# A change to a kernel

A Trainium2 kernel in Tile for eight cores. Each change is traced through the code before it is run; then its result is given, and at the end why.

## The inputs

From the reference program:

~~~python
kernel_name = 'mk_seq_preln_d1_jaxref_r8_961147'
_drawn_inputs = setup_float32
def setup_float32(seed: int=0):
    np.random.seed(seed)
    _w = jnp.asarray
    def _L0_attn_setup():
        import jax, jax.numpy as jnp
        import numpy as np
        import math
        B, S, DM = (1, 256, 512)
        H, HKV, HD = (32, 8, 128)
        EPS = 1e-06
        NEG_INF = -1e+30
        def _alibi_slopes(n_heads: int) -> np.ndarray:
            start = 2 ** (-2 ** (-(math.log2(n_heads) - 3)))
            return np.array([start * start ** i for i in range(n_heads)], dtype=np.float32)
        def _rmsnorm(t, w):
            tf = t.astype(jnp.float32)
            inv = jax.lax.rsqrt(jnp.mean(tf * tf, axis=-1, keepdims=True) + EPS)
            return (tf * inv * w).astype(t.dtype)
        key = jax.random.key(0)
        ks = jax.random.split(key, 5)
        std = 0.02
        return {'x': jax.random.normal(ks[0], (B, S, DM), dtype=jnp.float32), 'Wq': jax.random.normal(ks[1], (H * HD, DM), dtype=jnp.float32) * std, 'Wk': jax.random.normal(ks[2], (HKV * HD, DM), dtype=jnp.float32) * std, 'Wv': jax.random.normal(ks[3], (HKV * HD, DM), dtype=jnp.float32) * std, 'Wo': jax.random.normal(ks[4], (H * HD, DM), dtype=jnp.float32).T * (std / math.sqrt(2 * 32)), 'q_norm_w': jnp.ones((HD,), dtype=jnp.float32), 'k_norm_w': jnp.ones((HD,), dtype=jnp.float32)}
    _L0_attn_in = _L0_attn_setup()
    def _L0_ffn_setup():
        import jax, jax.numpy as jnp
        import numpy as np
        ALPHA = 32
        R = 16
        SCALING = ALPHA / R
        key = jax.random.key(0)
        k1, k2, k3, k4 = jax.random.split(key, 4)
        B_, S, D = (4, 256, 512)
        H, r, O = (8, R, 512)
        x = jax.random.normal(k1, (B_, S, D), dtype=jnp.float32)
        A = jax.random.normal(k2, (H, r, D), dtype=jnp.float32) * 0.02
        Bm = jax.random.normal(k3, (H, O, r), dtype=jnp.float32) * 0.02
        Wr = jax.random.normal(k4, (H, D), dtype=jnp.float32) * 0.02
        br = jnp.zeros((H,), dtype=jnp.float32)
        return {'x': x, 'A': A, 'B': Bm, 'Wr': Wr, 'br': br}
    _L0_ffn_in = _L0_ffn_setup()
    _d = {'L0_attn_x': _L0_attn_in['x'], 'L0_attn_Wq': _L0_attn_in['Wq'], 'L0_attn_Wk': _L0_attn_in['Wk'], 'L0_attn_Wv': _L0_attn_in['Wv'], 'L0_attn_Wo': _L0_attn_in['Wo'], 'L0_attn_q_norm_w': _L0_attn_in['q_norm_w'], 'L0_attn_k_norm_w': _L0_attn_in['k_norm_w'], 'L0_ffn_A': _L0_ffn_in['A'], 'L0_ffn_B': _L0_ffn_in['B'], 'L0_ffn_Wr': _L0_ffn_in['Wr'], 'L0_ffn_br': _L0_ffn_in['br']}
    _x0 = _d['L0_attn_x']
    _d['L0_attn_x'] = jax.random.normal(jax.random.fold_in(jax.random.key(0), 1), (2, 1024, 512), dtype=_x0.dtype)
    del _x0
    return _d
def setup_float32(seed=0):
    import zlib
    import numpy as np
    out = dict(_drawn_inputs(seed))
    spreads = {'L0_attn_q_norm_w': (1.0, 0.6), 'L0_attn_k_norm_w': (1.0, 0.6), 'L0_ffn_br': (0.0, 0.1)}
    factors = {'L0_attn_Wq': 3.269, 'L0_attn_Wk': 3.268}
    for name, (base, spread) in spreads.items():
        noise = np.random.default_rng([zlib.crc32(name.encode()), seed]).standard_normal(out[name].shape)
        drawn = base * np.exp(spread * noise) if base else spread * noise
        out[name] = jnp.asarray(drawn.astype(out[name].dtype))
    for name, factor in factors.items():
        out[name] = (out[name] * factor).astype(out[name].dtype)
    return out
def setup_inputs():
    return {k: jnp.asarray(v).astype(jnp.bfloat16) for k, v in setup_float32(0).items()}
~~~

## The kernel

This version passes the check below.

~~~python
import math
import numpy as np
from concourse import mybir
import concourse.bass as bass
from concourse.kernels.custom_comms.mesh import (
    tile_mesh_allgather_device,
    tile_mesh_reducescatter_device,
)
A = mybir.AluOpType
ET = mybir.EngineType
F = mybir.ActivationFunctionType
AX = mybir.AxisListType
BF = mybir.dt.bfloat16
F32 = mybir.dt.float32
GROUPS = [list(range(8))]
ALL = ("core_a", "core_b", "hbm")
B, S, D, HD, NH = 2, 1024, 512, 128, 4
CSHIFT = 8.0
NBINS = 44
PIECES = [(0, 0, 8), (1, 5, 3), (1, 2, 3), (1, 0, 2)]
UNITS = [(0, [h]) for h in range(NH)]
UNITS += [(1, [0, 1]), (1, [2, 3]), (2, [0, 1]), (2, [2, 3]), (3, [0, 1, 2, 3])]
TH = 12
def input_shard_spec():
    return {
        "L0_attn_Wq": (ALL, None),
        "L0_attn_Wk": (ALL, None),
        "L0_attn_Wv": (ALL, None),
        "L0_attn_Wo": (None, ALL),
    }
def _slopes():
    start = 2 ** (-2 ** (-(math.log2(32) - 3)))
    return np.array([start * start**i for i in range(32)], dtype=np.float32)
def merge(*streams):
    items = []
    for k, st in enumerate(streams):
        for i, f in enumerate(st):
            items.append(((i + 0.5) / len(st), k, i, f))
    for _, _, _, f in sorted(items, key=lambda t: t[:3]):
        f()
def kernel(tc, ins, outs):
    nc = tc.nc
    x, out = ins["L0_attn_x"], outs[0]
    V, SC, PE, GP = nc.vector, nc.scalar, nc.tensor, nc.gpsimd
    negsl = np.ascontiguousarray(
        np.broadcast_to(-_slopes().reshape(8, 1, NH), (8, 128, NH)).astype(np.float32)
    )
    sl_dram = nc.inline_tensor(negsl, name="neg_slopes")
    id_dram = nc.inline_tensor(np.eye(128, dtype=np.float32), name="ident_f32")
    with (
        tc.sbuf_pool(name="const", bufs=1) as cp,
        tc.sbuf_pool(name="big", bufs=1) as big,
        tc.psum_pool(name="ps", bufs=1) as pp,
        tc.sbuf_pool(name="wk", bufs=2) as wk,
        tc.sbuf_pool(name="fin", bufs=2) as fin,
    ):
        xT = big.tile([128, 4, 2048], BF, name="xT")
        wT = big.tile([128, 4, 768], BF, name="wT")
        wTc = big.tile([128, 4, 768], BF, name="wTc")
        woT = big.tile([128, NH, D], BF, name="woT")
        qkT = [big.tile([128, 5, S], BF, name=f"qkT{b}") for b in range(B)]
        vext = [big.tile([128, 8, 130], BF, name=f"vext{b}") for b in range(B)]
        aT = [big.tile([128, NH, S], BF, name=f"aT{b}") for b in range(B)]
        dec = [big.tile([128, S], BF, name=f"dec{h}") for h in range(NH)]
        def one(shape, dt, name):
            return pp.tile(shape, dt, name=name, tag="one", bufs=4)
        SC.preload_act_table_set("natural_log_exp_and_others")
        xf = x[:, :, :].rearrange("b s d -> (b s) d")
        def load_x(t):
            nc.sync.dma_start_transpose(
                out=xT[:, :, t * 256 : (t + 1) * 256], in_=xf[t * 256 : (t + 1) * 256, :]
            )
        nc.sync.dma_start_transpose(out=wT[:, :, 0:512], in_=ins["L0_attn_Wq"][:, :])
        load_x(0)
        nc.sync.dma_start_transpose(out=wT[:, :, 512:640], in_=ins["L0_attn_Wk"][:, :])
        nc.sync.dma_start_transpose(out=wT[:, :, 640:768], in_=ins["L0_attn_Wv"][:, :])
        for t in range(1, 8):
            load_x(t)
        delta = cp.tile([128, S], F32, name="delta")
        GP.iota(delta[:], pattern=[[1, S]], base=0, channel_multiplier=-1, allow_small_or_imprecise_dtypes=True)
        GP.tensor_scalar_max(out=delta[:, 0:128], in0=delta[:, 0:128], scalar1=0.0)
        pid = nc.gpsimd.partition_id()
        pid_sp = nc.sync.partition_id()
        nsl = cp.tile([128, NH], F32, name="nsl")
        GP.dma_start(out=nsl[:], in_=sl_dram[bass.ds(pid, 1), :, :].rearrange("o p h -> (o p) h"))
        ident_f = cp.tile([128, 128], F32, name="ident_f")
        nsl_e = cp.tile([128, NH], F32, name="nsl_e")
        V.tensor_scalar(out=nsl_e[:], in0=nsl[:], scalar1=128e-6 / math.sqrt(128.0), scalar2=None, op0=A.mult)
        SC.dma_start(out=ident_f[:], in_=id_dram[:, :])
        wqk = cp.tile([128, 2, 128], BF, name="wqk")
        SC.dma_start(out=wqk[:, 0, :], in_=ins["L0_attn_q_norm_w"][:].unsqueeze(0).to_broadcast([128, 128]))
        SC.dma_start(out=wqk[:, 1, :], in_=ins["L0_attn_k_norm_w"][:].unsqueeze(0).to_broadcast([128, 128]))
        ident = cp.tile([128, 128], BF, name="ident")
        V.tensor_copy(ident[:], ident_f[:])
        meanm = cp.tile([128, 128], BF, name="meanm")
        V.memset(meanm[:], 1.0 / 512)
        ones = cp.tile([128, 1], BF, name="ones")
        V.memset(ones[:], 1.0 / 512)
        wq_w = cp.tile([128, 128], BF, name="wq_w")
        V.tensor_tensor(out=wq_w[:], in0=wqk[:, 0, :], in1=wqk[:, 1, :], op=A.mult)
        for b in range(B):
            GP.memset(vext[b][:, :, 128:130], 1.0)
        eps5 = cp.tile([128, 1], F32, name="eps5")
        V.memset(eps5[:], 1e-5)
        cbias = cp.tile([128, 1], F32, name="cbias")
        V.memset(cbias[:], CSHIFT)
        def decay(h):
            SC.activation(dec[h][:], delta[:], F.Exp, bias=cbias[:], scale=nsl[:, h : h + 1])
            GP.affine_select(
                out=dec[h][:, 0:128], in_=dec[h][:, 0:128], pattern=[[1, 128]],
                compare_op=A.is_ge, fill=0.0, base=0, channel_multiplier=-1,
            )
        awT = cp.tile([128, 4, 136], BF, name="awT")
        bT = cp.tile([128, D], BF, name="bT")
        xoT = [cp.tile([128, 4, 16 * p[2]], BF, name=f"xoT{k}") for k, p in enumerate(PIECES)]
        vare = cp.tile([128, 16], F32, name="vare")
        rstd = cp.tile([128, 16], F32, name="rstd")
        EXS = math.sqrt(128.0) / 128e-6
        NT = 64 + NBINS + 1
        chk = cp.tile([128, NT], F32, name="chk")
        rls, acc = chk[:, 0:64], chk[:, 64 : 64 + NBINS]
        V.memset(acc, 1.0)
        lim = cp.tile([128, NT], F32, name="lim")
        V.memset(lim[:, 0:64], math.exp(10.0 - CSHIFT))
        V.memset(lim[:, 64 : 64 + NBINS], math.exp(62.0 + CSHIFT))
        V.memset(lim[:, 64 + NBINS : NT], math.exp(13.0))
        ones_f = cp.tile([128, 128], F32, name="ones_f")
        V.memset(ones_f[:], 1.0)
        bin_no = [0]
        def center(lo, hi):
            mp = one([128, 512], F32, "mean_ps")
            for c in range(4):
                PE.matmul(mp[:, 0 : hi - lo], lhsT=meanm[:], rhs=wT[:, c, lo:hi], start=c == 0, stop=c == 3)
            mb = wk.tile([128, 512], BF, name="mb")
            SC.activation(mb[:, 0 : hi - lo], mp[:, 0 : hi - lo], F.Copy)
            for c in range(4):
                V.tensor_tensor(out=wTc[:, c, lo:hi], in0=wT[:, c, lo:hi], in1=mb[:, 0 : hi - lo], op=A.subtract)
        xsq = {}
        def squares(eng, lo, hi, cs=range(4)):
            if lo not in xsq:
                xsq[lo] = wk.tile([128, 4, (hi - lo) * 128], BF, name="xsq", bufs=3)
            c0, c1 = cs[0], cs[-1] + 1
            xg = xT[:, c0:c1, lo * 128 : hi * 128]
            if eng is SC:
                SC.activation(xsq[lo][:, c0:c1, :], xg, F.Square)
            else:
                eng.tensor_tensor(out=xsq[lo][:, c0:c1, :], in0=xg, in1=xg, op=A.mult)
        def stats_mm(lo, hi, st):
            n = hi - lo
            for t in range(n):
                tok = slice((lo + t) * 128, (lo + t + 1) * 128)
                for c in range(4):
                    PE.matmul(st[:, t : t + 1], lhsT=xT[:, c, tok], rhs=ones[:], start=c == 0, stop=c == 3)
                for c in range(4):
                    PE.matmul(
                        st[:, n + t : n + t + 1], lhsT=xsq[lo][:, c, t * 128 : (t + 1) * 128], rhs=ones[:], start=c == 0, stop=c == 3
                    )
        def stats_post(lo, hi, st):
            n = hi - lo
            m2 = wk.tile([128, 4], F32, name="m2")
            SC.activation(m2[:, 0:n], st[:, 0:n], F.Square)
            V.scalar_tensor_tensor(out=vare[:, lo:hi], in0=st[:, n : 2 * n], scalar=1e-5, in1=m2[:, 0:n], op0=A.add, op1=A.subtract)
            lnv = wk.tile([128, 4], F32, name="lnv")
            SC.activation(lnv[:, 0:n], vare[:, lo:hi], F.Ln)
            SC.activation(rstd[:, lo:hi], lnv[:, 0:n], F.Exp, scale=-0.5)
        def qkv_ps(T):
            if T % 2 == 0 and T < TH:
                ps = pp.tile([128, S], F32, name="qkv_ps", tag="sp", bufs=2)
                return ps[:, 0:512], ps[:, 512:768], ps[:, 0:640], ps[:, 768:800]
            return one([128, 512], F32, "pq")[:], one([128, 256], F32, "pk")[:], None, None
        def qkv_mm(T, ps, lo, hi):
            for c in range(4):
                PE.matmul(ps, lhsT=xT[:, c, T * 128 : (T + 1) * 128], rhs=wTc[:, c, lo:hi], start=c == 0, stop=c == 3)
        def qkv(T):
            ps = qkv_ps(T)
            qkv_mm(T, ps[0], 0, 512)
            qkv_mm(T, ps[1], 512, 768)
            return ps
        tiles = {}
        def qkv_square(T):
            pq, pk, pqk, _ = tiles[T]
            sq = wk.tile([128, 5, 128], BF, name="sq", bufs=3)
            if pqk is not None:
                SC.activation(sq[:].rearrange("p h d -> p (h d)"), pqk, F.Square)
            else:
                SC.activation(sq[:, 0:4, :], pq.rearrange("p (h d) -> p h d", h=4), F.Square)
                SC.activation(sq[:, 4, :], pk[:, 0:128], F.Square)
            return sq
        def qkv_v(T):
            SC.activation(vext[T // 8][:, T % 8, 0:128], tiles[T][1][:, 128:256], F.Copy, scale=rstd[:, T : T + 1])
        def qkv_sum(sq):
            sh = wk.tile([128, 5, 64], BF, name="sh", bufs=3)
            V.tensor_tensor(out=sh[:], in0=sq[:, :, 0:64], in1=sq[:, :, 64:128], op=A.add)
            ss = wk.tile([128, 5], F32, name="ss", bufs=3)
            V.tensor_reduce(out=ss[:], in_=sh[:], axis=AX.X, op=A.add)
            return ss
        rr = {}
        def qkv_r(T, ss):
            r = wk.tile([128, 5], F32, name="r", bufs=3)
            SC.activation(r[:], ss[:], F.Ln, bias=vare[:, T : T + 1], scale=1.0 / 128e-6)
            SC.activation(r[:], r[:], F.Exp, scale=-0.5)
            rr[T] = r
        def qkv_norm(T):
            b, bt = T // 8, T % 8
            pq, pk, pqk, _ = tiles[T]
            r = rr[T]
            qkn = wk.tile([128, 640], BF, name="qkn", bufs=4)
            n, src = (4, pq) if pqk is None else (5, pqk)
            V.tensor_tensor(
                out=qkn[:, 0 : n * 128].rearrange("p (h d) -> p h d", h=n), in0=src.rearrange("p (h d) -> p h d", h=n),
                in1=r[:, 0:n].unsqueeze(2).to_broadcast([128, n, 128]), op=A.mult,
            )
            if pqk is None:
                SC.activation(qkn[:, 512:640], pk[:, 0:128], F.Copy, scale=r[:, 4:5])
            GP.tensor_tensor(out=qkn[:, 512:640], in0=qkn[:, 512:640], in1=wq_w[:], op=A.mult)
            nc.sync.dma_start_transpose(out=qkT[b][:, :, bt * 128 : (bt + 1) * 128], in_=qkn[:])
        xo = []
        a_nat = cp.tile([128, D], BF, name="a_nat")
        wr_nat = cp.tile([8, D], BF, name="wr_nat")
        b_nat = cp.tile([128, 4, 8, 16], BF, name="b_nat")
        br_t = cp.tile([128, 8], BF, name="br_t")
        def late_loads():
            nc.sync.dma_start_transpose(out=woT[:], in_=ins["L0_attn_Wo"][:, :])
            nc.sync.dma_start(out=a_nat[:], in_=ins["L0_ffn_A"][:, :, :].rearrange("h r d -> (h r) d"))
            nc.sync.dma_start(out=wr_nat[:], in_=ins["L0_ffn_Wr"][:, :])
            for c in range(4):
                nc.sync.dma_start(
                    out=b_nat[:, c],
                    in_=ins["L0_ffn_B"][:, c * 128 : (c + 1) * 128, :].rearrange("h o r -> o h r"),
                )
            nc.sync.dma_start(out=br_t[:], in_=ins["L0_ffn_br"][:].unsqueeze(0).to_broadcast([128, 8]))
            for k, (b, f0, nf) in enumerate(PIECES):
                src = x[b, f0 * 128 : (f0 + nf) * 128, :].rearrange("(f s p) d -> s p f d", s=8, p=16)
                xo_k = cp.tile([16 * nf, D], BF, name=f"xo{k}")
                nc.sync.dma_start(out=xo_k[:], in_=src[bass.ds(pid_sp, 1), :, :, :].rearrange("o p f d -> (o p) f d"))
                xo.append(xo_k)
        def ffn_center():
            am = wk.tile([128, 2], F32, name="am", bufs=1)
            V.tensor_reduce(out=am[:, 0:1], in_=a_nat[:], axis=AX.X, op=A.add)
            V.tensor_reduce(out=am[0:8, 1:2], in_=wr_nat[:], axis=AX.X, op=A.add)
            V.tensor_scalar(out=am[:, 0:1], in0=am[:, 0:1], scalar1=1.0 / 512, scalar2=None, op0=A.mult)
            V.tensor_scalar(out=am[0:8, 1:2], in0=am[0:8, 1:2], scalar1=1.0 / 512, scalar2=None, op0=A.mult)
            V.tensor_scalar(out=a_nat[:], in0=a_nat[:], scalar1=am[:, 0:1], scalar2=None, op0=A.subtract)
            V.tensor_scalar(out=wr_nat[:], in0=wr_nat[:], scalar1=am[0:8, 1:2], scalar2=None, op0=A.subtract)
        def ffn_prep():
            tp = one([128, 4, 136], BF, "tp")
            for c in range(4):
                PE.transpose(tp[:, c, 0:128], a_nat[:, c * 128 : (c + 1) * 128], ident[:])
                PE.transpose(tp[:, c, 128:136], wr_nat[:, c * 128 : (c + 1) * 128], ident[0:8, 0:8])
            V.tensor_copy(awT[:], tp[:])
            tp = one([128, 512], BF, "tp")
            for c in range(4):
                PE.transpose(tp[:, c * 128 : (c + 1) * 128], b_nat[:, c].rearrange("p h r -> p (h r)"), ident[:])
            V.tensor_copy(bT[:], tp[:])
            for k, p in enumerate(PIECES):
                M = 16 * p[2]
                tp = one([128, 4, M], BF, "tp")
                for c in range(4):
                    PE.transpose(tp[:, c, :], xo[k][:, c * 128 : (c + 1) * 128], ident[0:M, 0:M])
                V.tensor_copy(xoT[k][:], tp[:])
        def bins_of(units):
            bins = []
            for u in sorted(units, key=lambda u: (-u[2], u[0], u[1])):
                for bn in bins:
                    if sum(v[2] for v in bn) + u[2] <= S:
                        bn.append(u)
                        break
                else:
                    bins.append([u])
            return bins
        def att_scores(k, hs, P):
            b, f0, nf = PIECES[k]
            ilo, ihi = f0 * 128, (f0 + nf) * 128
            units = [(h, jb, ihi - max(ilo, 128 * jb)) for h in hs for jb in range(f0 + nf)]
            def do(gi, bn):
                sp = pp.tile([128, S], F32, name="sp", tag="sp", bufs=2)
                off = 0
                pos = []
                for h, jb, n in bn:
                    pos.append(off)
                    done = 0
                    while done < n:
                        w = min(n - done, 512 - (off + done) % 512)
                        PE.matmul(
                            sp[:, off + done : off + done + w],
                            lhsT=qkT[b][:, 4, jb * 128 : (jb + 1) * 128],
                            rhs=qkT[b][:, h, ihi - n + done : ihi - n + done + w],
                            start=True, stop=True,
                        )
                        done += w
                    off += n
                e = wk.tile([128, S], BF, name="e", bufs=3)
                nb = bin_no[0]
                bin_no[0] += 1
                SC.activation(e[:, 0:off], sp[:, 0:off], F.Exp, scale=EXS, accum_out=acc[:, nb : nb + 1])
                pt = wk.tile([128, S], BF, name=f"pt{gi}")
                for (h, jb, n), o in zip(bn, pos):
                    x0 = ihi - n - 128 * jb
                    V.tensor_tensor(out=pt[:, o : o + n], in0=e[:, o : o + n], in1=dec[h][:, x0 : x0 + n], op=A.mult)
                    P[h, jb] = (pt, o, ihi - n)
            return [lambda gi=gi, bn=bn: do(gi, bn) for gi, bn in enumerate(bins_of(units))]
        def att_values(k, hs, P):
            b, f0, nf = PIECES[k]
            res = []
            on = {}
            def grp(h, u0):
                if u0 == f0:
                    on[h] = wk.tile([128, 8, 128], BF, name="on")
                ibs = list(range(u0, min(u0 + 3, f0 + nf)))
                pv = one([128, 3, 129], F32, "pv")
                for u, ib in enumerate(ibs):
                    for jb in range(ib + 1):
                        pt, o, i0 = P[h, jb]
                        c0 = o + ib * 128 - i0
                        PE.matmul(pv[:, u, :], lhsT=pt[:, c0 : c0 + 128], rhs=vext[b][:, jb, 0:129], start=jb == 0, stop=jb == ib)
                n = len(ibs)
                rl = rls[:, (b * 4 + h) * 8 + u0 : (b * 4 + h) * 8 + u0 + n]
                V.reciprocal(rl, pv[:, 0:n, 128])
                V.tensor_tensor(
                    out=on[h][:, u0 - f0 : u0 - f0 + n, :], in0=pv[:, 0:n, 0:128],
                    in1=rl.unsqueeze(2).to_broadcast([128, n, 128]), op=A.mult,
                )
            def tr(h):
                tp = one([128, S], BF, "tpa")
                for f in range(nf):
                    PE.transpose(tp[:, f * 128 : (f + 1) * 128], on[h][:, f, :], ident[:])
                dst = aT[b][:, h, f0 * 128 : (f0 + nf) * 128]
                if b == 0:
                    V.tensor_copy(dst, tp[:, 0 : nf * 128])
                else:
                    SC.activation(dst, tp[:, 0 : nf * 128], F.Copy)
            for i, h in enumerate(hs):
                for u0 in range(f0, f0 + nf, 3):
                    res.append(lambda h=h, u0=u0: grp(h, u0))
            return res, [lambda h=h: tr(h) for h in hs]
        parts, reds = {}, {}
        part3 = cp.tile([128, PIECES[3][2], D + 2], BF, name="part3")
        V.memset(part3[:, :, D : D + 2], 0.0)
        def proj(k):
            b, f0, nf = PIECES[k]
            def do(f):
                if f == 0:
                    parts[k] = part3 if k == 3 else fin.tile([128, nf, D], BF, name="part")
                wp = one([128, D], F32, "wp")
                for h in range(NH):
                    PE.matmul(wp[:], lhsT=aT[b][:, h, (f0 + f) * 128 : (f0 + f + 1) * 128], rhs=woT[:, h, :], start=h == 0, stop=h == 3)
                if f % 2 == 0:
                    SC.activation(parts[k][:, f, 0:D], wp[:], F.Copy)
                else:
                    V.tensor_copy(parts[k][:, f, 0:D], wp[:])
            def rs():
                reds[k] = fin.tile([16 * nf, D + 2 if k == 3 else D], BF, name=f"red{k // 3}")
                tile_mesh_reducescatter_device(
                    tc, reds[k][:], parts[k][:], "R (S p) f n -> S (p f) n", replica_groups=GROUPS, op=A.add
                )
            return [lambda f=f: do(f) for f in range(nf)] + [rs]
        st = {}
        def ffn_a(k):
            M = 16 * PIECES[k][2]
            red = reds[k]
            tp = one([128, 4, M], BF, "tpf")
            for c in range(4):
                PE.transpose(tp[:, c, :], red[:, c * 128 : (c + 1) * 128], ident[0:M, 0:M])
            rT = fin.tile([128, 4, M], BF, name="rT")
            V.tensor_copy(rT[:], tp[:])
            x1 = fin.tile([M, D], F32, name="x1")
            V.tensor_tensor(out=x1[:], in0=red[:, 0:D], in1=xo[k][:], op=A.add)
            bs = fin.tile([M, 6], F32, name="bs")
            V.bn_stats(out=bs[:], in_=x1[:])
            mv = fin.tile([M, 2], F32, name="mv")
            V.bn_aggr(out=mv[:], in_=bs[:])
            rs = fin.tile([M, 1], F32, name="rs")
            SC.activation(rs[:], mv[:, 1:2], F.Ln, bias=eps5[0:M, :])
            SC.activation(rs[:], rs[:], F.Exp, scale=-0.5)
            st[k] = (rT, rs)
        def ffn_b(k):
            M = 16 * PIECES[k][2]
            rT, rs = st[k]
            lp = one([M, 136], F32, "lp")
            for n_, t_ in enumerate((xoT[k], rT)):
                for c in range(4):
                    PE.matmul(lp[:], lhsT=t_[:, c, :], rhs=awT[:, c, :], start=n_ + c == 0, stop=n_ == 1 and c == 3)
            lg = fin.tile([M, 8], F32, name="lg")
            V.scalar_tensor_tensor(out=lg[:], in0=lp[:, 128:136], scalar=rs[:], in1=br_t[0:M, :], op0=A.mult, op1=A.add)
            nm = fin.tile([M, 1], F32, name="nm")
            V.tensor_reduce(out=nm[:], in_=lg[:], axis=AX.X, op=A.max, negate=True)
            es = fin.tile([M, 8], F32, name="es")
            sm = fin.tile([M, 1], F32, name="sme")
            SC.activation(es[:], lg[:], F.Exp, bias=nm[:], accum_out=sm[:])
            rc = fin.tile([M, 1], F32, name="rc")
            V.reciprocal(rc[:], sm[:])
            V.tensor_scalar(out=rc[:], in0=rc[:], scalar1=rs[:], scalar2=16.0, op0=A.mult, op1=A.mult)
            lo = fin.tile([M, 8, 16], BF, name="lo")
            V.scalar_tensor_tensor(
                out=lo[:], in0=lp[:, 0:128].rearrange("p (h r) -> p h r", h=8), scalar=rc[:],
                in1=es[:].unsqueeze(2).to_broadcast([M, 8, 16]), op0=A.mult, op1=A.mult,
            )
            st[k] = lo
        def ffn_c(k):
            M = 16 * PIECES[k][2]
            lo = st[k]
            tp2 = one([128, M], BF, "tpl")
            PE.transpose(tp2[:], lo[:].rearrange("p h r -> p (h r)"), ident[0:M, 0:M])
            loT = fin.tile([128, M], BF, name="loT")
            V.tensor_copy(loT[:], tp2[:])
            st[k] = loT
        def ffn_d(k):
            b, f0, nf = PIECES[k]
            M = 16 * nf
            loT = st[k]
            fp = one([M, D], F32, "fp")
            PE.matmul(fp[:], lhsT=ident[0:M, 0:M], rhs=xo[k][:], start=True, stop=False)
            PE.matmul(fp[:], lhsT=ident[0:M, 0:M], rhs=reds[k][:, 0:D], start=False, stop=False)
            PE.matmul(fp[:], lhsT=loT[:], rhs=bT[:], start=False, stop=True)
            y = fin.tile([M, D], BF, name="y")
            SC.activation(y[:], fp[:], F.Copy)
            ev = fin.tile([M, 8, D], BF, name="ev")
            tile_mesh_allgather_device(tc, ev[:], y[:], "R P F -> S P R F", replica_groups=GROUPS)
            dst = out[b, f0 * 128 : (f0 + nf) * 128, :].rearrange("(f s p) d -> p f s d", s=8, p=16)
            nc.sync.dma_start(out=dst, in_=ev[:])
        def guard():
            nt = NT + 64
            ok = wk.tile([128, nt], F32, name="ok", bufs=1)
            V.tensor_tensor(out=ok[:, 0:NT], in0=chk[:], in1=lim[:], op=A.is_le)
            V.tensor_scalar(out=ok[:, NT:nt], in0=rls, scalar1=math.exp(-75.0), scalar2=None, op0=A.is_ge)
            okc = wk.tile([128, 1], F32, name="okc", bufs=1)
            V.tensor_reduce(out=okc[:], in_=ok[:], axis=AX.X, op=A.add)
            cnt = one([128, 1], F32, "okp")
            PE.matmul(cnt[:], lhsT=ones_f[:], rhs=okc[:], start=True, stop=True)
            V.tensor_scalar(
                out=part3[:, 0, D : D + 2], in0=cnt[:].to_broadcast([128, 2]), scalar1=128.0 * nt - 0.5, scalar2=None, op0=A.is_lt
            )
        def read_guard():
            fi = fin.tile([1, 1], mybir.dt.int32, name="fi", bufs=1)
            V.tensor_scalar(out=fi[:], in0=reds[3][0:1, D : D + 1], scalar1=1.0, scalar2=None, op0=A.min)
            return fi
        def slow_tile(b, T, hs=range(NH)):
            n = (T + 1) * 128
            GP.iota(delta[:, 0:n], pattern=[[-1, n]], base=T * 128, channel_multiplier=1, allow_small_or_imprecise_dtypes=True)
            for h in hs:
                sp = pp.tile([128, S], F32, name="sp", tag="sp", bufs=2)
                for lo in range(0, n, 512):
                    hi = min(lo + 512, n)
                    PE.matmul(sp[:, lo:hi], lhsT=qkT[b][:, h, T * 128 : n], rhs=qkT[b][:, 4, lo:hi], start=True, stop=True)
                z = wk.tile([128, S], F32, name="z", tag="xsq", bufs=3)
                V.scalar_tensor_tensor(out=z[:, 0:n], in0=delta[:, 0:n], scalar=nsl_e[:, h : h + 1], in1=sp[:, 0:n], op0=A.mult, op1=A.add)
                GP.affine_select(
                    out=z[:, n - 128 : n], in_=z[:, n - 128 : n], pattern=[[-1, 128]],
                    compare_op=A.is_ge, fill=-1e30, base=0, channel_multiplier=1,
                )
                nm = wk.tile([128, 1], F32, name="nmx")
                V.tensor_reduce(out=nm[:], in_=z[:, 0:n], axis=AX.X, op=A.max, negate=True)
                V.tensor_scalar(out=nm[:], in0=nm[:], scalar1=EXS, scalar2=None, op0=A.mult)
                p = wk.tile([128, S], BF, name="p", tag="e", bufs=3)
                SC.activation(p[:, 0:n], z[:, 0:n], F.Exp, bias=nm[:], scale=EXS)
                tp = one([128, S], BF, "tps")
                for j in range(T + 1):
                    PE.transpose(tp[:, j * 128 : (j + 1) * 128], p[:, j * 128 : (j + 1) * 128], ident[:])
                pT = wk.tile([128, S], BF, name="pT", tag="pt0", bufs=2)
                V.tensor_copy(pT[:, 0:n], tp[:, 0:n])
                pv = one([128, 129], F32, "pvs")
                for j in range(T + 1):
                    PE.matmul(pv[:], lhsT=pT[:, j * 128 : (j + 1) * 128], rhs=vext[b][:, j, 0:129], start=j == 0, stop=j == T)
                on = wk.tile([128, 128], BF, name="ons", tag="on", bufs=2)
                rl = wk.tile([128, 1], F32, name="rlx")
                V.reciprocal(rl[:], pv[:, 128:129])
                V.tensor_scalar(out=on[:], in0=pv[:, 0:128], scalar1=rl[:], scalar2=None, op0=A.mult)
                tq = one([128, 128], BF, "tqs")
                PE.transpose(tq[:], on[:], ident[:])
                V.tensor_copy(aT[b][:, h, T * 128 : n], tq[:])
        def ffn(k):
            return [lambda f=f: f(k) for f in (ffn_a, ffn_b, ffn_c, ffn_d)]
        with tc.manual_schedule(engines={ET.PE, ET.Activation, ET.DVE, ET.Pool, ET.SP}):
            center(0, 512)
            tiles[0], tiles[1] = qkv_ps(0), qkv_ps(1)
            squares(V, 0, 2)
            decay(0)
            qkv_mm(0, tiles[0][0], 0, 512)
            decay(1)
            decay(2)
            center(512, 768)
            decay(3)
            stats_mm(0, 2, tiles[0][3])
            qkv_mm(1, tiles[1][0], 0, 512)
            junk = wk.tile([128, 4, 128], BF, name="junk", tag="mb", bufs=2)
            SC.activation(junk[:], wTc[:, :, 640:768], F.Square, accum_out=chk[:, 64 + NBINS : NT])
            qkv_mm(0, tiles[0][1], 512, 768)
            stats_post(0, 2, tiles[0][3])
            qkv_mm(1, tiles[1][1], 512, 768)
            sqs = [qkv_square(0)]
            qkv_v(0)
            squares(V, 2, 4)
            for c in range(4):
                squares(GP, 4, 8, [c])
            sss = [qkv_sum(sqs[0])]
            def step(T):
                if T >= 2:
                    tiles[T] = qkv(T)
                if T == 2:
                    stats_mm(2, 4, tiles[T][3])
                if T == 4:
                    stats_mm(4, 8, tiles[T][3])
                if T in (6, 10):
                    stats_mm(T + 2, T + 6, tiles[T][3])
                sqs.append(qkv_square(T))
                if T == 2:
                    stats_post(2, 4, tiles[T][3])
                if T == 4:
                    stats_post(4, 8, tiles[T][3])
                if T in (6, 10):
                    stats_post(T + 2, T + 6, tiles[T][3])
                if T < 9:
                    squares(GP, 8 if T < 5 else 12, 12 if T < 5 else 16, [(T - 1) % 4])
                qkv_r(T - 1, sss[T - 1])
                sss.append(qkv_sum(sqs[T]))
                qkv_norm(T - 1)
                qkv_v(T)
            for T in range(1, TH):
                step(T)
            Ps = [{} for _ in UNITS]
            first = att_scores(UNITS[0][0], UNITS[0][1], Ps[0])
            merge([lambda T=T: step(T) for T in range(TH, 16)], first)
            qkv_r(15, sss[15])
            qkv_norm(15)
            late_loads()
        with tc.manual_schedule(engines={ET.PE}):
            units = UNITS
            fills = {
                1: [ffn_center, ffn_prep],
                4: proj(0),
                6: proj(1) + ffn(0)[0:2],
                7: ffn(0)[2:4],
                8: proj(2) + ffn(1)[0:2],
            }
            for n, (k, hs) in enumerate(units):
                vals, trs = att_values(k, hs, Ps[n])
                nxt = att_scores(units[n + 1][0], units[n + 1][1], Ps[n + 1]) if n + 1 < len(units) else []
                merge(vals + trs, nxt, fills.get(n, []))
            p3 = proj(3)
            for f in p3[:-1] + [guard, p3[-1]]:
                f()
            for f in ffn(1)[2:4]:
                f()
            a2, a3 = ffn(2), ffn(3)
            for f in (a2[0], a2[1], a2[2], a2[3], a3[0], a3[1], a3[2], a3[3]):
                f()
                if f is a3[0]:
                    fi = read_guard()
            assert bin_no[0] <= NBINS
            unsafe = nc.values_load(fi[0:1, 0:1], min_val=0, max_val=1)
            with tc.If(unsafe != 0, preferred_fallthrough_block=False):
                for b in range(B):
                    for T in range(8):
                        slow_tile(b, T)
                V.memset(part3[:, :, D : D + 2], 0.0)
                for k in range(len(PIECES)):
                    for f in proj(k) + ffn(k):
                        f()
~~~

## The check

Each version is built for the chip and then run in the instruction-level simulator with its race detector on. The run must end, and the outputs must be finite and agree with the reference within bounds. A version can fail by a data race, a semaphore race, a deadlock, NaN or inf, wrong values, a read of memory that it has not written, or a refusal by the build. The simulator fills memory that was never written with NaN and refuses most reads of bytes that still belong to an earlier tile. Tile gives a tile its slot at its first write; tiles of one tag take their slots in the order in which the code first writes them, while other ready work may be reordered; a deadlock over slots is found when the kernel is built. The race detector takes semaphore waits and drains, with what follows from them, as order. Queue order serves between TensorE's matmuls and transposes, except in the row-tile case below; on another engine it does not order a compute instruction's write after an earlier compute instruction's read, whatever the distance. It also counts as data races, when nothing orders them, two engines on one PSUM bank and 32-partition quadrant, reads included; two matmuls from different row tiles of one tiling mode into one bank and quadrant; and two Pool instructions in which different Q7 cores both read or both write the same 16 partitions, the cores being counted from each operand's start partition. A wait on an engine's compute instruction covers its earlier compute instructions. Most reads of SBUF or PSUM bytes last written under another tensor's name are refused, padding included.

## Change 1, to the kernel above

~~~diff
--- before.py
+++ after.py
@@ -18,6 +18,10 @@
 CSHIFT = 8.0
 NBINS = 44
 PIECES = [(0, 0, 8), (1, 5, 3), (1, 2, 3), (1, 0, 2)]
+FFN = [[0], [1], [3, 2]]
+ROW = {0: 0, 1: 0, 3: 0, 2: 16 * PIECES[3][2]}
+ROWS = [sum(16 * PIECES[k][2] for k in ks) for ks in FFN]
+OF = {k: g for g, ks in enumerate(FFN) for k in ks}
 UNITS = [(0, [h]) for h in range(NH)]
 UNITS += [(1, [0, 1]), (1, [2, 3]), (2, [0, 1]), (2, [2, 3]), (3, [0, 1, 2, 3])]
 TH = 12
@@ -31,11 +35,12 @@
 def _slopes():
     start = 2 ** (-2 ** (-(math.log2(32) - 3)))
     return np.array([start * start**i for i in range(32)], dtype=np.float32)
-def merge(*streams):
+def merge(*streams, lead=0.0):
     items = []
     for k, st in enumerate(streams):
+        lo = lead if k == len(streams) - 1 else 0.0
         for i, f in enumerate(st):
-            items.append(((i + 0.5) / len(st), k, i, f))
+            items.append((lo + (1 - lo) * (i + 0.5) / len(st), k, i, f))
     for _, _, _, f in sorted(items, key=lambda t: t[:3]):
         f()
 def kernel(tc, ins, outs):
@@ -112,7 +117,7 @@
             )
         awT = cp.tile([128, 4, 136], BF, name="awT")
         bT = cp.tile([128, D], BF, name="bT")
-        xoT = [cp.tile([128, 4, 16 * p[2]], BF, name=f"xoT{k}") for k, p in enumerate(PIECES)]
+        xoT = [cp.tile([128, 4, M], BF, name=f"xoT{g}") for g, M in enumerate(ROWS)]
         vare = cp.tile([128, 16], F32, name="vare")
         rstd = cp.tile([128, 16], F32, name="rstd")
         EXS = math.sqrt(128.0) / 128e-6
@@ -210,11 +215,13 @@
                 out=qkn[:, 0 : n * 128].rearrange("p (h d) -> p h d", h=n), in0=src.rearrange("p (h d) -> p h d", h=n),
                 in1=r[:, 0:n].unsqueeze(2).to_broadcast([128, n, 128]), op=A.mult,
             )
-            if pqk is None:
+            if pqk is None and T >= TH:
+                V.tensor_scalar(out=qkn[:, 512:640], in0=pk[:, 0:128], scalar1=r[:, 4:5], scalar2=None, op0=A.mult)
+            elif pqk is None:
                 SC.activation(qkn[:, 512:640], pk[:, 0:128], F.Copy, scale=r[:, 4:5])
             GP.tensor_tensor(out=qkn[:, 512:640], in0=qkn[:, 512:640], in1=wq_w[:], op=A.mult)
             nc.sync.dma_start_transpose(out=qkT[b][:, :, bt * 128 : (bt + 1) * 128], in_=qkn[:])
-        xo = []
+        xo = [cp.tile([M, D], BF, name=f"xo{g}") for g, M in enumerate(ROWS)]
         a_nat = cp.tile([128, D], BF, name="a_nat")
         wr_nat = cp.tile([8, D], BF, name="wr_nat")
         b_nat = cp.tile([128, 4, 8, 16], BF, name="b_nat")
@@ -231,9 +238,9 @@
             nc.sync.dma_start(out=br_t[:], in_=ins["L0_ffn_br"][:].unsqueeze(0).to_broadcast([128, 8]))
             for k, (b, f0, nf) in enumerate(PIECES):
                 src = x[b, f0 * 128 : (f0 + nf) * 128, :].rearrange("(f s p) d -> s p f d", s=8, p=16)
-                xo_k = cp.tile([16 * nf, D], BF, name=f"xo{k}")
-                nc.sync.dma_start(out=xo_k[:], in_=src[bass.ds(pid_sp, 1), :, :, :].rearrange("o p f d -> (o p) f d"))
-                xo.append(xo_k)
+                nc.sync.dma_start(
+                    out=xo[OF[k]][ROW[k] : ROW[k] + 16 * nf, :], in_=src[bass.ds(pid_sp, 1), :, :, :].rearrange("o p f d -> (o p) f d")
+                )
         def ffn_center():
             am = wk.tile([128, 2], F32, name="am", bufs=1)
             V.tensor_reduce(out=am[:, 0:1], in_=a_nat[:], axis=AX.X, op=A.add)
@@ -252,8 +259,7 @@
             for c in range(4):
                 PE.transpose(tp[:, c * 128 : (c + 1) * 128], b_nat[:, c].rearrange("p h r -> p (h r)"), ident[:])
             V.tensor_copy(bT[:], tp[:])
-            for k, p in enumerate(PIECES):
-                M = 16 * p[2]
+            for k, M in enumerate(ROWS):
                 tp = one([128, 4, M], BF, "tp")
                 for c in range(4):
                     PE.transpose(tp[:, c, :], xo[k][:, c * 128 : (c + 1) * 128], ident[0:M, 0:M])
@@ -305,7 +311,7 @@
             on = {}
             def grp(h, u0):
                 if u0 == f0:
-                    on[h] = wk.tile([128, 8, 128], BF, name="on")
+                    on[h] = wk.tile([128, 8 if b == 0 else 3, 128], BF, name=f"on{b}", bufs=2 if b == 0 else 4)
                 ibs = list(range(u0, min(u0 + 3, f0 + nf)))
                 pv = one([128, 3, 129], F32, "pv")
                 for u, ib in enumerate(ibs):
@@ -340,7 +346,7 @@
             b, f0, nf = PIECES[k]
             def do(f):
                 if f == 0:
-                    parts[k] = part3 if k == 3 else fin.tile([128, nf, D], BF, name="part")
+                    parts[k] = part3 if k == 3 else fin.tile([128, nf, D], BF, name=f"part{min(k, 1)}", bufs=1 + min(k, 1))
                 wp = one([128, D], F32, "wp")
                 for h in range(NH):
                     PE.matmul(wp[:], lhsT=aT[b][:, h, (f0 + f) * 128 : (f0 + f + 1) * 128], rhs=woT[:, h, :], start=h == 0, stop=h == 3)
@@ -349,22 +355,26 @@
                 else:
                     V.tensor_copy(parts[k][:, f, 0:D], wp[:])
             def rs():
-                reds[k] = fin.tile([16 * nf, D + 2 if k == 3 else D], BF, name=f"red{k // 3}")
+                g = OF[k]
+                w = D + 2 if g == 2 else D
+                if g not in reds:
+                    reds[g] = fin.tile([ROWS[g], w], BF, name=f"red{g}", bufs=1)
+                dst = reds[g][ROW[k] : ROW[k] + 16 * nf, 0 : D + 2 if k == 3 else D]
                 tile_mesh_reducescatter_device(
-                    tc, reds[k][:], parts[k][:], "R (S p) f n -> S (p f) n", replica_groups=GROUPS, op=A.add
+                    tc, dst, parts[k][:], "R (S p) f n -> S (p f) n", replica_groups=GROUPS, op=A.add
                 )
             return [lambda f=f: do(f) for f in range(nf)] + [rs]
         st = {}
-        def ffn_a(k):
-            M = 16 * PIECES[k][2]
-            red = reds[k]
+        def ffn_a(g):
+            M = ROWS[g]
+            red = reds[g]
             tp = one([128, 4, M], BF, "tpf")
             for c in range(4):
                 PE.transpose(tp[:, c, :], red[:, c * 128 : (c + 1) * 128], ident[0:M, 0:M])
             rT = fin.tile([128, 4, M], BF, name="rT")
-            V.tensor_copy(rT[:], tp[:])
+            SC.activation(rT[:], tp[:], F.Copy)
             x1 = fin.tile([M, D], F32, name="x1")
-            V.tensor_tensor(out=x1[:], in0=red[:, 0:D], in1=xo[k][:], op=A.add)
+            V.tensor_tensor(out=x1[:], in0=red[:, 0:D], in1=xo[g][:], op=A.add)
             bs = fin.tile([M, 6], F32, name="bs")
             V.bn_stats(out=bs[:], in_=x1[:])
             mv = fin.tile([M, 2], F32, name="mv")
@@ -372,52 +382,51 @@
             rs = fin.tile([M, 1], F32, name="rs")
             SC.activation(rs[:], mv[:, 1:2], F.Ln, bias=eps5[0:M, :])
             SC.activation(rs[:], rs[:], F.Exp, scale=-0.5)
-            st[k] = (rT, rs)
-        def ffn_b(k):
-            M = 16 * PIECES[k][2]
-            rT, rs = st[k]
-            lp = one([M, 136], F32, "lp")
-            for n_, t_ in enumerate((xoT[k], rT)):
+            st[g] = (rT, rs, x1)
+        def ffn_b(g):
+            M = ROWS[g]
+            rT, rs, x1 = st[g]
+            lp = one([128, 8 + M], F32, "lp")
+            for n_, t_ in enumerate((xoT[g], rT)):
                 for c in range(4):
-                    PE.matmul(lp[:], lhsT=t_[:, c, :], rhs=awT[:, c, :], start=n_ + c == 0, stop=n_ == 1 and c == 3)
+                    PE.matmul(lp[0:M, 0:8], lhsT=t_[:, c, :], rhs=awT[:, c, 128:136], start=n_ + c == 0, stop=n_ == 1 and c == 3)
+            for n_, t_ in enumerate((xoT[g], rT)):
+                for c in range(4):
+                    PE.matmul(lp[:, 8 : 8 + M], lhsT=awT[:, c, 0:128], rhs=t_[:, c, :], start=n_ + c == 0, stop=n_ == 1 and c == 3)
+            low = fin.tile([128, M], F32, name="low")
+            SC.activation(low[:], lp[:, 8 : 8 + M], F.Copy)
             lg = fin.tile([M, 8], F32, name="lg")
-            V.scalar_tensor_tensor(out=lg[:], in0=lp[:, 128:136], scalar=rs[:], in1=br_t[0:M, :], op0=A.mult, op1=A.add)
+            V.scalar_tensor_tensor(out=lg[:], in0=lp[0:M, 0:8], scalar=rs[:], in1=br_t[0:M, :], op0=A.mult, op1=A.add)
             nm = fin.tile([M, 1], F32, name="nm")
             V.tensor_reduce(out=nm[:], in_=lg[:], axis=AX.X, op=A.max, negate=True)
-            es = fin.tile([M, 8], F32, name="es")
+            es = fin.tile([M, 8, 16], BF, name="es")
             sm = fin.tile([M, 1], F32, name="sme")
-            SC.activation(es[:], lg[:], F.Exp, bias=nm[:], accum_out=sm[:])
+            SC.activation(es[:], lg[:].unsqueeze(2).to_broadcast([M, 8, 16]), F.Exp, bias=nm[:], accum_out=sm[:])
             rc = fin.tile([M, 1], F32, name="rc")
             V.reciprocal(rc[:], sm[:])
-            V.tensor_scalar(out=rc[:], in0=rc[:], scalar1=rs[:], scalar2=16.0, op0=A.mult, op1=A.mult)
-            lo = fin.tile([M, 8, 16], BF, name="lo")
-            V.scalar_tensor_tensor(
-                out=lo[:], in0=lp[:, 0:128].rearrange("p (h r) -> p h r", h=8), scalar=rc[:],
-                in1=es[:].unsqueeze(2).to_broadcast([M, 8, 16]), op0=A.mult, op1=A.mult,
-            )
-            st[k] = lo
-        def ffn_c(k):
-            M = 16 * PIECES[k][2]
-            lo = st[k]
-            tp2 = one([128, M], BF, "tpl")
-            PE.transpose(tp2[:], lo[:].rearrange("p h r -> p (h r)"), ident[0:M, 0:M])
+            V.tensor_scalar(out=rc[:], in0=rc[:], scalar1=rs[:], scalar2=256.0, op0=A.mult, op1=A.mult)
+            st[g] = (low, es, rc, x1)
+        def ffn_c(g):
+            M = ROWS[g]
+            low, es, rc, x1 = st[g]
+            et = one([128, M], BF, "et")
+            PE.transpose(et[:], es[:].rearrange("p h r -> p (h r)"), ident[0:M, 0:M])
             loT = fin.tile([128, M], BF, name="loT")
-            V.tensor_copy(loT[:], tp2[:])
-            st[k] = loT
-        def ffn_d(k):
-            b, f0, nf = PIECES[k]
-            M = 16 * nf
-            loT = st[k]
+            V.tensor_tensor(out=loT[:], in0=low[:], in1=et[:], op=A.mult)
+            st[g] = (loT, rc, x1)
+        def ffn_d(g):
+            M = ROWS[g]
+            loT, rc, x1 = st[g]
             fp = one([M, D], F32, "fp")
-            PE.matmul(fp[:], lhsT=ident[0:M, 0:M], rhs=xo[k][:], start=True, stop=False)
-            PE.matmul(fp[:], lhsT=ident[0:M, 0:M], rhs=reds[k][:, 0:D], start=False, stop=False)
-            PE.matmul(fp[:], lhsT=loT[:], rhs=bT[:], start=False, stop=True)
+            PE.matmul(fp[:], lhsT=loT[:], rhs=bT[:], start=True, stop=True)
             y = fin.tile([M, D], BF, name="y")
-            SC.activation(y[:], fp[:], F.Copy)
+            V.scalar_tensor_tensor(out=y[:], in0=fp[:], scalar=rc[:], in1=x1[:], op0=A.mult, op1=A.add)
             ev = fin.tile([M, 8, D], BF, name="ev")
             tile_mesh_allgather_device(tc, ev[:], y[:], "R P F -> S P R F", replica_groups=GROUPS)
-            dst = out[b, f0 * 128 : (f0 + nf) * 128, :].rearrange("(f s p) d -> p f s d", s=8, p=16)
-            nc.sync.dma_start(out=dst, in_=ev[:])
+            for k in FFN[g]:
+                b, f0, nf = PIECES[k]
+                dst = out[b, f0 * 128 : (f0 + nf) * 128, :].rearrange("(f s p) d -> p f s d", s=8, p=16)
+                (SC if k == 3 else nc.sync).dma_start(out=dst, in_=ev[ROW[k] : ROW[k] + 16 * nf])
         def guard():
             nt = NT + 64
             ok = wk.tile([128, nt], F32, name="ok", bufs=1)
@@ -432,7 +441,7 @@
             )
         def read_guard():
             fi = fin.tile([1, 1], mybir.dt.int32, name="fi", bufs=1)
-            V.tensor_scalar(out=fi[:], in0=reds[3][0:1, D : D + 1], scalar1=1.0, scalar2=None, op0=A.min)
+            V.tensor_scalar(out=fi[:], in0=reds[2][0:1, D : D + 1], scalar1=1.0, scalar2=None, op0=A.min)
             return fi
         def slow_tile(b, T, hs=range(NH)):
             n = (T + 1) * 128
@@ -461,7 +470,7 @@
                 pv = one([128, 129], F32, "pvs")
                 for j in range(T + 1):
                     PE.matmul(pv[:], lhsT=pT[:, j * 128 : (j + 1) * 128], rhs=vext[b][:, j, 0:129], start=j == 0, stop=j == T)
-                on = wk.tile([128, 128], BF, name="ons", tag="on", bufs=2)
+                on = wk.tile([128, 128], BF, name="ons", tag="on1", bufs=4)
                 rl = wk.tile([128, 1], F32, name="rlx")
                 V.reciprocal(rl[:], pv[:, 128:129])
                 V.tensor_scalar(out=on[:], in0=pv[:, 0:128], scalar1=rl[:], scalar2=None, op0=A.mult)
@@ -526,26 +535,31 @@
         with tc.manual_schedule(engines={ET.PE}):
             units = UNITS
             fills = {
-                1: [ffn_center, ffn_prep],
+                2: [ffn_center],
+                3: [ffn_prep],
                 4: proj(0),
-                6: proj(1) + ffn(0)[0:2],
-                7: ffn(0)[2:4],
+                6: proj(1) + ffn(0)[0:1],
+                7: ffn(0)[1:4],
                 8: proj(2) + ffn(1)[0:2],
             }
+            left = []
             for n, (k, hs) in enumerate(units):
                 vals, trs = att_values(k, hs, Ps[n])
                 nxt = att_scores(units[n + 1][0], units[n + 1][1], Ps[n + 1]) if n + 1 < len(units) else []
-                merge(vals + trs, nxt, fills.get(n, []))
+                merge(vals[:1] + left + vals[1:], nxt, fills.get(n, []), lead=0.3)
+                left = trs
+            for f in left:
+                f()
             p3 = proj(3)
             for f in p3[:-1] + [guard, p3[-1]]:
                 f()
             for f in ffn(1)[2:4]:
                 f()
-            a2, a3 = ffn(2), ffn(3)
-            for f in (a2[0], a2[1], a2[2], a2[3], a3[0], a3[1], a3[2], a3[3]):
+            fa, fb, fc, fd = ffn(2)
+            fa()
+            fi = read_guard()
+            for f in (fb, fc, fd):
                 f()
-                if f is a3[0]:
-                    fi = read_guard()
             assert bin_no[0] <= NBINS
             unsafe = nc.values_load(fi[0:1, 0:1], min_val=0, max_val=1)
             with tc.If(unsafe != 0, preferred_fallthrough_block=False):
@@ -553,6 +567,7 @@
                     for T in range(8):
                         slow_tile(b, T)
                 V.memset(part3[:, :, D : D + 2], 0.0)
-                for k in range(len(PIECES)):
-                    for f in proj(k) + ffn(k):
+                reds.clear()
+                for g, ks in enumerate(FFN):
+                    for f in sum([proj(k) for k in ks], []) + ffn(g):
                         f()
~~~

### Trace

1. The diff, hunk by hunk.
 - Tables: `FFN`, `ROW`, `ROWS`, `OF` give `ROWS` = [128, 48, 80], `ROW[3]` = 0, `ROW[2]` = 32, and `OF` = {0:0, 1:1, 3:2, 2:2}.
 - `merge` gains `lead`, which shifts the last stream's positions.
 - `xoT` and `xo` become three group tiles, and the x loads write row slices.
 - `qkv_norm`: for T >= 12 the K scaling moves from ScalarE to VectorE (PSUM to SBUF).
 - `ffn_prep` loops over groups.
 - `on` splits into tags `on0` (2 slots) and `on1` (4 slots).
 - `part` splits into `part0` (1) and `part1` (2).
 - `reds` is keyed by group, and piece 2 lands in rows 32..79.
 - `ffn_a` to `ffn_d` are rewritten: the low-rank product is computed transposed, `es` is [M, 8, 16], and the residual comes from `x1`.
 - `read_guard` reads `reds[2]`; `slow_tile` uses tag `on1`.
 - Main loop: fills move, and transposes are delayed by one unit through `left`.
 - Slow path: `reds.clear()`, then a loop over groups.

2. Row slices. `xo[2]` receives rows 0:32 (piece 3) and 32:80 (piece 2), which covers all 80. `red2` is [80, 514]: piece 2 writes rows 32:80, columns 0:512, and piece 3 writes rows 0:32, columns 0:514. `ffn_a` reads columns 0:512 of all rows, and `read_guard` reads row 0, column 512. Columns 512:514 of rows 32:80 are never written and never read. The body of `tile_mesh_reducescatter_device` is left out, so whether its internal instructions accept a 48-row destination starting at partition 32 cannot be read here.

3. The K scaling. `V.tensor_scalar(out=qkn[:, 512:640], in0=pk[:, 0:128], scalar1=r[:, 4:5], ...)` has one PSUM tensor input and a [128, 1] scalar, and writes SBUF. The same columns were written by ScalarE before. This is legal for VectorE.

4. FFN arithmetic. `es` repeats each exponential 16 times, so `sm` is 16 times the softmax sum. `rc` = rs·256/(16·sum) = 16·rs/sum, the old factor. `loT` = low·et uses one SBUF and one PSUM input, and `low` was copied to SBUF first. Since `rc` is per row, it may be applied after the `bT` matmul. `y` = fp·rc + x1, where x1 = red + xo, so the residual is kept.
 `lp` is [128, 8+M] F32, at most 544 bytes, which is one bank. Its second group's start clears bits in quadrants of the first, but that group has already finished. The PSUM page of the Trainium skill says only bits, not data, are cleared, so columns 0:8 survive.

5. Tag lives. In units 0 to 3 each unit's single `on0` tile is written in `vals[0]`, while the previous one awaits its transpose in `left`: two live, two slots. At unit 8 the first group meets two tiles left from unit 7, so three are live. Those two are transposed and three more groups follow, so four are live against four slots. No deadlock appears. `part0` has one user in the normal path. Space changes roughly cancel (`on` +3072, `part` -2048, `red` about -1 KiB, `xo` -1024, `low` +1024).

6. The delayed transposes against the fills. Question: are all four heads of aT written before `proj` reads them? `proj(0)` is in `fills[4]`, and its `do(f)` runs `for h in range(NH)` with `lhsT=aT[b][:, h, (f0 + f) * 128 : ...]`, so head 3 is included.
 Unit 3 is `(0, [3])`. Its `trs` holds one transpose, which is the only normal-path writer of `aT[0][:, 3, 0:1024]`. It is now emitted not in unit 3 but in unit 4, as `left`.

7. Unit 4 by hand. `UNITS[4]` = (1, [0, 1]), with f0 = 5 and nf = 3. `range(5, 8, 3)` gives one group per head, so `vals` has 2 items. Stream 0 is `vals[:1] + left + vals[1:]` = [grp h0, tr(3), grp h1], at (i+0.5)/3 = 0.167, 0.500, 0.833.
 The last stream is `proj(0)`, with 8 + 1 = 9 items at 0.3 + 0.7·(i+0.5)/9 = 0.339, 0.417, 0.494, 0.572, and so on to 0.961.
 After sorting, `do(0)`, `do(1)` and `do(2)` come before `tr(3)` at 0.500. Their fourth matmul reads `aT[0][:, 3, 0:128]`, then 128:256, then 256:384, before `SC`/`V` have copied head 3 there. For b == 0 the copy is `V.tensor_copy(dst, tp[:, 0 : nf * 128])`, inside `tr(3)`.

8. Could scheduling rescue this? PE is in `manual_schedule(engines={ET.PE})`, so its order follows the code. In any case, dependencies are built from traced order: the read comes first, so the later copy must wait for it and not the reverse. Could these bytes have been filled earlier? `aT` comes from `big` with bufs=1. It was first written for head 0, and heads 0, 1 and 2 were transposed in units 1, 2 and 3. No memset covers `aT`, and `slow_tile` writes it only later. Head 3's bytes are therefore unwritten at these reads.

9. The other fills. Unit 6 has stream 0 = [grp, tr(2), tr(3), grp] at 0.125, 0.375, 0.625, 0.875. `proj(1)` plus one FFN step makes 5 items at 0.37, 0.51, 0.65, and so on. `do(0)` at 0.37 precedes both transposes, and `do(1)` at 0.51 precedes `tr(3)`; both read piece 1's unwritten columns.
 Unit 8 has 4 + 2 = 6 items in stream 0, with transposes at 0.25 and 0.417, while `proj(2)` starts at 0.358, ahead of the second transpose. The same defect appears three times. `proj(3)` runs after `for f in left`, so it is safe.

10. Weighing. The unseen reduce-scatter body leaves a possible build refusal for the destination at partition 32. The read of head 3 of `aT[0]` ahead of its only writer is certain on every schedule, and it is the earliest of the three such reads. Those bytes hold the simulator's NaN fill, so a report as NaN is the close alternative. The forecast is a failure by a read of memory never written, at `proj(0)` `do(0)` in unit 4.

Verdict before the run: it reads memory that it has not written, or goes out of bounds (chance of passing: 3 in 100).

### Result

The version read memory that it had not written, or went out of bounds.

~~~text
concourse.bass_interp.WorkerFailure: Worker process crashed during simulation: 1 (exit code 1), 2 (exit code 1), 3 (exit code 1), 4 (exit code 1), 5 (exit code 1), 6 (exit code 1), 7 (exit code 1), 8 (exit code 1)
Worker 1 raised RuntimeError: Attempt to read data for sbuf tensor aT0_117 (id: 14) accessed memory that's uninitialized
(The other workers' errors are in this exception's `raised`, and on stderr.)
~~~

## Trying a fix

Steps 6 to 9 hold the fault: `aT0_117` in the message is `aT[0]`, whose head 3 `proj(0)` reads in unit 4 ahead of `tr(3)`. Units 6 and 8 repeat the slip. The repair must emit `left` before every item of the fills, keeping the first value group ahead of it.

~~~diff
--- before.py
+++ after.py
@@ -547,5 +547,7 @@
                 vals, trs = att_values(k, hs, Ps[n])
                 nxt = att_scores(units[n + 1][0], units[n + 1][1], Ps[n + 1]) if n + 1 < len(units) else []
-                merge(vals[:1] + left + vals[1:], nxt, fills.get(n, []), lead=0.3)
+                for f in vals[:1] + left:
+                    f()
+                merge(vals[1:], nxt, fills.get(n, []), lead=0.3)
                 left = trs
             for f in left:
~~~

Each delayed transpose now comes after one value group and before the first fill, so all four heads are written ahead of `proj(0)`, `proj(1)` and `proj(2)`. Live `on` tiles stay at two and four, tile sizes are unchanged, and the scores still follow the last users of their `pt` slots. The failing version had reached simulation. The remaining risk is a hidden fault in the regrouped feed-forward part or in the reduce-scatter into row 32. Chance of passing: 80 in 100.

The patched version passed the check.

The run confirms that the failure is gone with every transpose in `left` issued before `proj(0)`, `proj(1)` and `proj(2)`; the patched version was not run on a chip. The patch cures the fault. It gives up the mixing of the first value group and `left` with the next unit's scores. A `lead` above 0.625 in the `merge` call of change 1 would also place all fills after `left`; no run tried it. No run tested the feed-forward regrouping alone.

## Why change 1 failed

A dependency follows the order in which the code issues accesses, so a later write cannot be made to precede an earlier read. The rule comes from the code and the failing run. Before the change, `merge(vals + trs, ...)` issued each unit's transposes within that unit, so unit 3 had written head 3 before unit 4 began `proj(0)`.

The result on a chip would be harmed: these matmuls would use whatever the SBUF held and the reduce-scatter would spread it to the result. No chip run is shown.

The trace in hindsight. The forecast was right, by the true cause. Steps 6 and 7 decided it: one late writer at 0.500, against reads starting at 0.339. Recounted, the positions in steps 7 and 9 hold.

Step 2 left the reduce-scatter body unseen; the patched version keeps the destination at partition 32, so that doubt is settled for the build and the simulator. Step 8 leans on `manual_schedule` following code order, but its dependency argument stands without it. Step 9's further reads in units 6 and 8 are real in the code, though the failing run does not show them; the patched version issues those reads after their transposes.

To carry over. When a change defers a tile's writer into a later merged stream, compute the sort position of that writer and of each reader in the other streams: a reader issued first reads bytes that the later write cannot supply.
